# A change to a kernel

A Trainium2 kernel in raw Bass for eight cores. Each change is traced through the code before it is run; then its result is given, and at the end why.

## The inputs

From the reference program:

~~~python
kernel_name = 'mk_seq_preln_d1_jaxref_1024_4bc8af'
~~~

The reference program's inputs, by name, type and shape, before any split over the cores:

~~~text
L0_attn_x: float32 [4, 4096, 1024]
L0_attn_Wq: float32 [1024, 1024]
L0_attn_bq: float32 [1024]
L0_attn_Wk: float32 [1024, 1024]
L0_attn_bk: float32 [1024]
L0_attn_Wv: float32 [1024, 1024]
L0_attn_bv: float32 [1024]
L0_attn_Wo: float32 [1024, 1024]
L0_attn_bo: float32 [1024]
L0_ffn_wqkv: float32 [2, 1024, 1536]
L0_ffn_q_scale: float32 [2, 64]
L0_ffn_k_scale: float32 [2, 64]
L0_ffn_wo: float32 [2, 512, 1024]
L0_ffn_ln_g: float32 [2, 1024]
L0_ffn_ln_b: float32 [2, 1024]
L0_ffn_w1: float32 [2, 1024, 5460]
L0_ffn_b1: float32 [2, 5460]
L0_ffn_w2: float32 [2, 2730, 1024]
L0_ffn_b2: float32 [2, 1024]
~~~

## The kernel

This version passes the check below. Parts that the changes do not touch are left out, as marked.

~~~python
import numpy as np
import ml_dtypes
import contextlib
import dataclasses
import concourse.bass as bass
import concourse.mybir as mybir
from concourse.bass_utils import run_bass_kernel_spmd
from concourse.alu_op_type import AluOpType as OP
F32 = mybir.dt.float32
BF16 = mybir.dt.bfloat16
AF = mybir.ActivationFunctionType
AX = mybir.AxisListType.X
bfloat16 = ml_dtypes.bfloat16
B, T, DIM = 4, 4096, 1024
HEADS, HD = 8, 64
HID = 2730
NJ = 22
NEG = -30000.0
TINY = 1e-24
EPS = 1e-5
WIN = 2816
U0 = 508
NOWN = WIN - U0
HALF0 = 2308
NWT = WIN // 128
NXT = 32
GW = 384
NG = 6
RING = 1152
RW1 = 5
OTW = 392
T0 = (-508, 1280)
def kcol(u):
    return (u - 128) % RING
def vslot(u):
    return ((u - 128) % RING) // 128
@dataclasses.dataclass
class Step:
# ... lines 39 to 47 left out
    b0: int = 0
    b1: int = 0
    j0: int = 0
    j1: int = 0
@dataclasses.dataclass
class KvGroup:
# ... lines 54 to 56 left out
    qn: int
    qc: int
@dataclasses.dataclass
class AttTile:
# ... lines 61 to 65 left out
    nk: int
    qc: int
    mask: int
    mc: int
KVG = [KvGroup(0, 0, 128, 0, 0), KvGroup(0, 128, 384, 4, 0)]
# ... lines 71 to 74 left out
TILES = []
# ... lines 76 to 82 left out
NT = len(TILES)
GT = [[k for k in range(NT) if TILES[k].l == f // NG and TILES[k].g == f % NG] for f in range(2 * NG)]
GN = [sum(TILES[k].m for k in ks) for ks in GT]
def kv_jobs(kg):
    G = KVG[kg]
    return [(1, p) for p in range(4)] + ([(0, p) for p in range(4)] if G.qn else [])
# ... lines 89 to 97 left out
class Order:
    def __init__(self):
        self.steps, self.by, self.turn, self.count = [], {}, dict(a=0, t=0, v=0, b0=0, b1=0), {}
    def put(self, kind, **at):
        s = Step(kind, **at)
        s.n = self.count.get(kind, 0)
        self.count[kind] = s.n + 1
        holds = {"x": ("t" if s.i % 2 == 0 else "v",) if s.i < NWT else (), "f_tr": ("t",), "f_k": ("a",),
                 "f_v": ("a",), "f_r": ("a",), "f_a": ("a",), "f_b": ("a",), "os": ("a",), "ot": ("t",),
                 "ox2": ("b0", "b1"), "oy": ("v",), "kq": ("a",), "kr": ("t", "v"), "vp": ("a",), "S": ("a",),
                 "T": ("t",), "A": ("v",) if s.h == 0 else (), "wo": ("a",), "l2": ("a",), "w1": ("b0", "b1"),
                 "w2": ("b0",) if s.h == 0 else ("b1",), "xt": ("a",), "wx": ("a",)}.get(kind, ())
        if kind == "A" and s.h > 0:
            s.v = self.turn["v"] - 1
        for b in holds:
# ... lines 113 to 120 left out
            else:
                s.b1 = self.turn[b]
            self.turn[b] += 1
        self.steps.append(s)
# ... lines 125 to 171 left out
def kv_groups_of(f):
    return [0, 1, 2] if f == 0 else [8, 9] if f == 6 else [f + 2] if f < 6 else [f + 3]
# ... lines 174 to 190 left out
def a_part(f, left):
    out = []
    if f < 2 * NG:
        tail = []
        if f >= 0:
            at = GT[f][-1]
            tail = {0: [("wm", dict(i=at))], 2: [("l1", dict(i=at))], 4: [("ln", dict(i=at))],
                    5: [("l2", dict(i=at, g=f))]}
            if at + 1 < NT:
                tail[1] = [("xl", dict(i=at + 1))]
# ... lines 201 to 213 left out
    if f == NG:
        out += [("w2ld", dict(l=1)), ("b2ld", dict(l=1))]
    for j in range(NJ):
        n = NJ * f + j
        out.append(("w1", dict(l=f // NG, g=f, i=j)))
        if n + RW1 < 2 * NG * NJ:
            out.append(("w1l", dict(l=(n + RW1) // NJ // NG, i=n + RW1)))
    return out
def b_part(f):
# ... lines 223 to 225 left out
    slots = len(units) + 3 if units else 2 * (hi - lo)
    parts = [(n, j) for n in range(lo, hi) for j in range(NJ)]
    out, later, at_part, started = [], {}, 0, []
    if 0 <= nxt + 1 < 2 * NG:
# ... lines 230 to 234 left out
    def ffn(upto):
        nonlocal at_part
        while at_part < upto:
            n, j0 = parts[at_part]
            j1 = min(NJ, j0 + upto - at_part)
            if j0 == 0:
                if n + 2 < hi and not (n + 2 == hi - 1 and units):
# ... lines 242 to 247 left out
            else:
                out.append(("wp", dict(l=l, i=n, h=W2N[n][2], j0=j0, j1=j1)))
            if j1 == NJ:
                out.append(("we", dict(l=l, i=n)))
                out.append(("st", dict(l=l, i=n)))
# ... lines 253 to 255 left out
    def cast(n):
        return [("xc", dict(i=n)), ("xt", dict(i=n))]
    if nxt == 0:
        out.append(("xl", dict(i=0)))
    for k in range(slots):
# ... lines 261 to 278 left out
        if 0 <= k - 3 < len(units):
            at, h = units[k - 3]
            if h == HEADS - 1:
                out.append(("wo", dict(i=at)))
                if at != GT[nxt][-1]:
# ... lines 284 to 287 left out
                    later.setdefault(k + 2, []).append(("ln", dict(i=at)))
                    later.setdefault(k + 3, []).append(("l2", dict(i=at, g=nxt)))
                    if f >= 0 and at == GT[nxt][0]:
                        later.setdefault(k + 1, []).append(("rl", dict(i=hi - 1)))
# ... lines 292 to 297 left out
        for kind, at in piece:
# ... lines 299 to 304 left out
    for kind, at in part:
        o.put(kind, **at)
    for f in range(2 * NG):
        for kind, at in a_part(f, left):
            o.put(kind, **at)
        part, left = b_part(f)
        for kind, at in part:
# ... lines 312 to 314 left out
ORDER = whole_order()
STEPS, BY = ORDER.steps, ORDER.by
def key_pieces(tile):
    out, p, n = [], 0, 128 * tile.nk
    while p < n:
        w = min(n - p, RING - kcol(tile.k0 + p), 512 - p if p < 512 else n - p)
        out.append((p, kcol(tile.k0 + p), w))
        p += w
    return out
def mask_pieces(tile):
    if tile.mask == 4:
        return [(0, 128), (512, 128)]
    n = 128 * tile.nk
    return [(p, min(512, n - p)) for p in range(0, n, 512)]
def x2_no(i):
    return 16 * len([k for k in range(3, i + 1) if k % 8 == i % 8])
def xf_no(i):
    return 16 * len([k for k in range(3, i + 1) if k % 3 == i % 3])
def xin_no(i):
    return 16 * sum(3 if TILES[k].m == 4 else 2 for k in range(i % 2, i + 1, 2))
def v_last(l, g):
    of = [BY["vp", n].a for n in range(V0[KV0[l] + g + 1])]
    return [max(a for a in of if a % 2 == q) // 2 + 1 for q in range(2)]
def av_done(u):
    if u % HEADS == HEADS - 1:
        return 1, BY["A", u].v + 1
    return 0, 7 * (u // HEADS) + u % HEADS + 1
def _rotary_tables(t_abs):
# ... lines 343 to 348 left out
    sc = base[None, :] ** power[:, None]
    dup = lambda a: np.concatenate([a, a], axis=1)
    cos, sin, sc = dup(np.cos(fr)), dup(np.sin(fr)), dup(sc)
    sign = np.where(np.arange(HD) < 32, -1.0, 1.0)[None, :]
    tabs = [8.0 * cos * sc, 8.0 * sin * sc * sign, cos / sc, sin / sc * sign]
    return np.stack([np.tile(a.T, (2, 1)) for a in tabs], axis=1).astype(bfloat16)
def _masks(t0):
    r, c = np.arange(128)[:, None], np.arange(640)[None, :]
    out = []
    for i in range(5):
        bad = (c < r) | (c > r + 512) | (t0 + 128 * i + c < 0)
        out.append(np.where(bad, NEG, 0.0))
    q, k = U0 + np.arange(4)[:, None], 384 + np.arange(128)[None, :]
    mini = np.where((k > q) | (t0 + k < 0), NEG, 0.0)
    return np.concatenate(out, axis=1).astype(bfloat16), mini.astype(bfloat16)
# ... lines 364 to 385 left out
def _summary_columns(tok):
    out = np.zeros((NXT * 128, 64), np.float32)
    for r in range(NXT * 128):
        t = tok[r]
        if t == 0:
            out[r, 0] = 1.0
        elif 0 < t <= 4032:
            out[r, (t + 63) // 64] = 1.0 / 64
    return out.reshape(NXT, 128, 64).transpose(1, 0, 2).reshape(128, NXT * 64).astype(bfloat16)
def _prep_core(inp, b, s):
# ... lines 396 to 410 left out
    d = {
        "xs": xs.reshape(NXT, 128, DIM),
        "ind": _summary_columns(tok),
        "ident": np.eye(128, dtype=bfloat16),
        "blk1": (ii[:, None] // 64 == ii[None, :] // 64).astype(bfloat16),
        "swap": swap.astype(bfloat16),
# ... lines 417 to 428 left out
    for l in range(2):
# ... lines 430 to 432 left out
        d[f"qk{l}"] = np.ascontiguousarray(np.stack(
            [np.tile(np.asarray(inp[n][l]), 2) for n in ("L0_ffn_q_scale", "L0_ffn_k_scale")], axis=1))
        d[f"lgb{l}"] = np.concatenate([cols(inp["L0_ffn_ln_g"][l]), cols(inp["L0_ffn_ln_b"][l])], axis=1)
        w1, b1 = np.asarray(inp["L0_ffn_w1"][l]), np.asarray(inp["L0_ffn_b1"][l])
        pad = np.zeros((2, DIM, NJ * 128), np.float32)
        pad[0, :, :HID], pad[1, :, :HID] = w1[:, HID:], w1[:, :HID]
        d[f"w1_{l}"] = np.ascontiguousarray(
            pad.reshape(2, 8, 128, NJ, 128).transpose(3, 2, 0, 1, 4).reshape(NJ, 128, 2048))
        bp = np.zeros((2, NJ * 128), np.float32)
        bp[0, :HID], bp[1, :HID] = b1[HID:], b1[:HID]
        d[f"b1_{l}"] = np.concatenate([cols(bp[0]), cols(bp[1])], axis=1)
        w2 = np.zeros((NJ * 128, DIM), np.float32)
        w2[:HID] = np.asarray(inp["L0_ffn_w2"][l])
        d[f"w2_{l}"] = np.ascontiguousarray(w2.reshape(NJ, 128, DIM).transpose(1, 0, 2))
        d[f"b2_{l}"] = np.asarray(inp["L0_ffn_b2"][l]).reshape(1, DIM)
    return d
def build_program():
    nc = bass.Bass("TRN2", target_bir_lowering=False)
    es = contextlib.ExitStack()
    def din(name, shape, dt=F32):
        return nc.dram_tensor(name, list(shape), dt, kind="ExternalInput").ap()
    xs_d = din("xs", [NXT, 128, DIM])
    ind_d = din("ind", [128, NXT * 64], BF16)
    ident_d = din("ident", [128, 128], BF16)
    blk1_d = din("blk1", [128, 128], BF16)
    swap_d = din("swap", [128, 128], BF16)
# ... lines 459 to 471 left out
    qk_d = [din(f"qk{l}", [128, 2]) for l in range(2)]
    lgb_d = [din(f"lgb{l}", [128, 16]) for l in range(2)]
    w1_d = [din(f"w1_{l}", [NJ, 128, 2048]) for l in range(2)]
    b1_d = [din(f"b1_{l}", [128, 44]) for l in range(2)]
    w2_d = [din(f"w2_{l}", [128, NJ, DIM]) for l in range(2)]
    b2_d = [din(f"b2_{l}", [1, DIM]) for l in range(2)]
    out_d = nc.dram_tensor("out", [NOWN, DIM], F32, kind="ExternalOutput").ap()
    def dsp(name, shape, dt=F32):
        return nc.dram_tensor(name, list(shape), dt, kind="Internal").ap()
# ... lines 481 to 484 left out
    xT_d = [dsp(f"xT_sp{l}", [8, 128, WIN + 1], BF16) for l in range(2)]
    w1b_d = [dsp(f"w1b_sp{l}", [NJ, 128, 2048], BF16) for l in range(2)]
    w2b_d = dsp("w2b_sp", [128, NJ, DIM], BF16)
    def sem(name):
        return es.enter_context(nc.semaphore(name))
    with es:
        def sbt(name, shape, dt, at=es):
            return at.enter_context(nc.sbuf_tensor(name, list(shape), dt))[:]
        ident = sbt("identb", [128, 128], BF16)
        blk1 = sbt("blk1b", [128, 128], BF16)
        swapm = sbt("swapb", [128, 128], BF16)
# ... lines 496 to 500 left out
        qk = [sbt(f"qkb{l}", [128, 2], F32) for l in range(2)]
        lgb = [sbt(f"lgbb{l}", [128, 16], F32) for l in range(2)]
        b1 = [sbt(f"b1b{l}", [128, 44], F32) for l in range(2)]
        sta = sbt("sta", [128, 16], F32)
        bst = sbt("bst", [128, 24], F32)
# ... lines 506 to 537 left out
        e1.close()
        w2s = sbt("w2s", [128, NJ * DIM], BF16)
        kr = sbt("kring", [128, 4 * RING], BF16)
        vr = sbt("vring", [128, 9 * 512], BF16)
# ... lines 542 to 553 left out
        xin = [sbt(f"xin{i}", [128, DIM], F32) for i in range(2)]
        hn = sbt("hn", [128, DIM], BF16)
        hT = sbt("hT", [128, 8 * 388], BF16)
        ms = sbt("ms", [128, NJ * 388], BF16)
        gl = [sbt(f"gl{i}", [128, 388], BF16) for i in range(2)]
        w1r = [sbt(f"w1r{i}", [128, 2048], BF16) for i in range(RW1)]
        rs = [sbt(f"rs{i}", [128, 512], F32) for i in range(4)]
        x2l = [sbt(f"x2l{i}", [128, 512], F32) for i in range(2)]
        x1b = [sbt(f"x1b{i}", [128, 512], BF16) for i in range(2)]
        x1t = [sbt(f"x1t{i}", [128, 512], BF16) for i in range(2)]
        b2b = sbt("b2b", [128, DIM], F32)
        xtl = x2l[0][0:1, :]
        pg = es.enter_context(nc.psum_tensor("pg", [128, 1024], F32))[:]
        pa = [es.enter_context(nc.psum_tensor(f"pa{i}", [128, 1024], F32))[:] for i in range(2)]
        ptb = es.enter_context(nc.psum_tensor("pt", [128, 1024], BF16))[:]
        pv = es.enter_context(nc.psum_tensor("pv", [128, 512], F32))[:]
        ptf, pvb = ptb.bitcast(F32), pv.bitcast(BF16)
        pab = [pa[i].bitcast(BF16) for i in range(2)]
        full_a, free_a = [sem("full_a0"), sem("full_a1")], [sem("free_a0"), sem("free_a1")]
        full_t, free_t = sem("full_t"), sem("free_t")
        full_v, free_v = sem("full_v"), sem("free_v")
        full_b = [sem("full_b0"), sem("full_b1")]
        free_b = [sem("free_b0"), sem("free_b1")]
        s_c0, s_c1, s_zf = sem("const_first"), sem("const"), sem("zero_fill")
        s_x = [sem(f"x_in{i}") for i in range(6)]
        s_fw = [sem(f"fold_w{i}") for i in range(4)]
        s_mk = [sem(f"mask_rows{i}") for i in range(6)]
        s_xo = [sem(f"xo_in{i}") for i in range(8)]
        s_x2s = [sem(f"x2_out{i}") for i in range(8)]
        s_xfs = [sem(f"xf_out{i}") for i in range(3)]
        s_arow = sem("bias_row")
        s_xts = [sem(f"xT_out{i}") for i in range(2)]
        s_w1c = [sem(f"w1_cast{i}") for i in range(8)]
        s_w1c1 = sem("w1_cast_second")
        s_wq, s_wo, s_w2, s_b2 = sem("wqkv_in"), sem("wo_in"), sem("w2_in"), sem("b2_in")
        s_w1 = [sem(f"w1_in{i}") for i in range(RW1)]
        s_w2c, s_w2b = sem("w2_cast_second"), sem("w2_in_second")
        s_xtl, s_tw, s_tail = sem("tail_in"), sem("tail_add"), sem("tail_out")
        s_xT, s_rot = sem("xT_in"), sem("rot_in")
        s_xin = [sem(f"xin_in{i}") for i in range(2)]
        s_ms = [sem(f"mid_out{i}") for i in range(2)]
        s_rl = [sem(f"rs_in{i}") for i in range(4)]
        s_x2l = [sem(f"x2_in{i}") for i in range(2)]
        s_rst = [sem(f"rs_out{i}") for i in range(4)]
        s_x1s = [sem(f"x1T_out{i}") for i in range(2)]
        s_init = sem("init")
        s_st, s_ln, s_rstd, s_xn, s_pi = (sem(nm) for nm in ("x_stat", "x_ln", "x_rstd", "x_norm", "x_sum"))
        s_sumd, s_suma = sem("summ_dve"), sem("summ_act")
        s_ra, s_oe, s_on = sem("xo_bias"), sem("o_exp"), sem("o_norm")
        s_ost, s_oln, s_ors, s_oap, s_ozc, s_oc = (sem(nm) for nm in (
            "o_stat", "o_ln", "o_rstd", "o_apply", "o_edge", "o_cast"))
        s_ph = sem("phase")
        s_kd, s_rnd = sem("k_done"), sem("rn_done")
        s_mx, s_nrm, s_av = sem("s_max"), sem("s_norm"), sem("av_done")
        s_lst, s_lln, s_lrs, s_lap = (sem(nm) for nm in ("h_stat", "h_ln", "h_rstd", "h_apply"))
        s_rad0, s_rad, s_xc = sem("rs_b2"), sem("rs_add"), sem("x1_cast")
        def slot_a(a):
            return pa[a % 2], a // 2
        N_C0, N_C1 = 2, 16
        def mask_of(tile, p, w):
            if tile.mask == 5:
                return minit[0:4, p:p + w]
            lo = 640 * tile.mask + tile.mc + p
            return maskt[:, lo:lo + w]
        def own(u):
            return u - U0
        def sync_program(sy):
            sy.dma_start(out=ident, in_=ident_d).then_inc(s_c0, 16)
            sy.dma_start(out=xr[0], in_=xs_d[0]).then_inc(s_x[0], 16)
            sy.dma_start(out=ind, in_=ind_d).then_inc(s_c0, 16)
            for s in STEPS:
                k, i, n, l = s.kind, s.i, s.n, s.l
                if k == "x":
                    if 0 < i < 5:
                        sy.dma_start(out=xr[i], in_=xs_d[i]).then_inc(s_x[i], 16)
                    j = i + 5
                    if j < NXT:
                        if j >= 6:
                            sy.wait_ge(s_xn, j - 5)
                        sy.dma_start(out=xr[j % 6], in_=xs_d[j]).then_inc(s_x[j % 6], 16)
                    if i == 8:
                        for dst, src in ((blk1, blk1_d), (swapm, swap_d), (maskt, masks_d), (minit, mini_d), (zc, zc_d),
                                         (oleft, oleft_d), (qk[0], qk_d[0]), (qk[1], qk_d[1]), (lgb[0], lgb_d[0]),
                                         (lgb[1], lgb_d[1]), (b1[0], b1_d[0]), (b1[1], b1_d[1]), (bqf, bq_d),
                                         (bkf, bk_d), (bvf, bv_d), (bob, bo_d[0:1, :].partition_broadcast(128))):
                            sy.dma_start(out=dst, in_=src).then_inc(s_c1, 16)
                        sy.dma_start(out=xT_d[0][:, :, 0:1].rearrange("c p u -> p c u"),
                                     in_=zerob_d[:, :, 0:1], allow_slow_non_contiguous=True).then_inc(s_zf, 16)
                        sy.dma_start(out=xT_d[1][:, :, 384:509].rearrange("c p u -> p c u"),
                                     in_=zerob_d).then_inc(s_zf, 16)
                elif k == "ph":
                    sy.wait_ge(s_ph, i + 1)
                elif k == "oxl":
                    if i == 0:
                        for old in (BY["f_k", 0].a, BY["f_v", 0].a):
                            sy.wait_ge(full_a[old % 2], old // 2 + 1)
                    if i >= 8:
                        sy.wait_ge(s_oap, i - 7)
# ... lines 652 to 663 left out
                elif k == "w1l":
                    if i >= RW1:
                        sy.wait_ge(full_b[1], BY["w1", i - RW1].b1 + 1)
                    j = i % NJ
                    if l == 0:
                        sy.wait_ge(s_w1c[j // 3], 16)
# ... lines 670 to 672 left out
                elif k == "kvl":
                    G = KVG[s.g]
# ... lines 675 to 694 left out
                elif k == "xl":
                    X = TILES[i]
# ... lines 697 to 722 left out
                elif k == "w2ld" and l == 1:
                    sy.wait_ge(full_b[1], BY["w2", W2N0[NG] - 1].b1 + 1)
                    sy.wait_ge(s_w2c, 128)
                    for c in range(2):
# ... lines 727 to 729 left out
                elif k == "rl":
                    f, at, hf = W2N[i]
                    X = TILES[at]
# ... lines 733 to 745 left out
                elif k == "rx":
                    f, at, hf = W2N[i]
                    X = TILES[at]
# ... lines 749 to 754 left out
        def gpsimd_program(gp):
            gp.memset(eps, EPS)
            gp.memset(tiny, TINY).then_inc(s_init, 1)
            for s in STEPS:
# ... lines 759 to 768 left out
                elif k == "ph":
# ... lines 770 to 773 left out
                    for q in range(2):
                        gp.wait_ge(s_xts[q], 16 * (NWT // 2))
                    gp.memset(phc, 0.0).then_inc(s_ph, 1)
                elif k == "wqld":
                    if l == 0:
# ... lines 779 to 793 left out
                elif k == "w1c":
                    j0, j1 = 3 * i, min(3 * i + 3, NJ)
                    gp.dma_start(out=w1b_d[l][j0:j1], in_=w1_d[l][j0:j1]).then_inc(s_w1c[i] if l == 0 else s_w1c1, 16)
                elif k == "w2c":
                    j0, j1 = 3 * i, min(3 * i + 3, NJ)
                    gp.dma_start(out=w2b_d[:, j0:j1, :], in_=w2_d[1][:, j0:j1, :]).then_inc(s_w2c, 16)
                elif k == "ora":
# ... lines 801 to 818 left out
                elif k == "wm":
                    X, W = TILES[i], BY["wo", i]
# ... lines 821 to 844 left out
                elif k == "st":
                    f, at, hf = W2N[i]
                    X, W = TILES[at], BY["w2", i]
                    gp.wait_ge(free_b[hf], (W.b1 if hf else W.b0) + 1)
                    dst = x1_d if X.l == 0 else out_d
                    gp.dma_start(out=dst[own(X.q0):own(X.q0) + X.m, 512 * hf:512 * hf + 512],
                                 in_=rs[i % 4][0:X.m, :]).then_inc(s_rst[i % 4], 16)
                elif k == "xt":
                    f, at, hf = W2N[i]
                    X = TILES[at]
# ... lines 855 to 861 left out
        def tensor_program(t):
            t.wait_ge(s_c0, 16 * N_C0)
            for s in STEPS:
                k, i, n, l = s.kind, s.i, s.n, s.l
                ps, a = slot_a(s.a)
                if k == "x":
                    t.wait_ge(s_xn, i + 1)
                    if i < NWT:
# ... lines 870 to 873 left out
                        for c in range(8):
                            mm = t.transpose(dst[:, 128 * c:128 * c + 128], xn[i % 4][:, 128 * c:128 * c + 128], ident)
                        mm.then_inc(full, 1)
                    for hf in range(2):
# ... lines 878 to 880 left out
                elif k == "f_tr":
# ... lines 882 to 884 left out
                    for c in range(8):
                        mm = t.transpose(ptb[:, 64 * c:64 * c + 64], summ[0:64, 128 * c:128 * c + 128],
                                         ident[0:64, 0:64])
                    mm.then_inc(full_t, 1)
                elif k in ("f_k", "f_v"):
# ... lines 890 to 922 left out
                elif k == "ph":
                    t.wait_ge(s_ph, i + 1)
                elif k == "os":
                    if i == 0:
# ... lines 927 to 941 left out
                elif k == "ot":
                    t.wait_ge(s_on, i + 1)
                    t.wait_ge(free_t, s.t)
                    for c in range(8):
                        mm = t.transpose(ptb[:, 128 * c:128 * c + 128], po[i % 3][:, 128 * c:128 * c + 128], ident)
                    mm.then_inc(full_t, 1)
                elif k == "ox2":
                    t.wait_ge(free_t, BY["ot", i].t + 1)
                    for hf in range(2):
                        turn = s.b1 if hf else s.b0
                        if turn > 0:
                            t.wait_ge(free_b[hf], turn)
                        for c in range(8):
                            mm = t.matmul(pg[:, 512 * hf:512 * hf + 512], pto[i % 2][:, 128 * c:128 * c + 128],
                                          Bw[:, DIM * c + 512 * hf:DIM * c + 512 * hf + 512],
                                          start=(c == 0), stop=(c == 7))
                        mm.then_inc(full_b[hf], 1)
                elif k == "oy":
                    t.wait_ge(s_oc, i + 1)
                    t.wait_ge(free_v, s.v)
                    for c in range(8):
                        mm = t.transpose(pvb[:, 128 * c:128 * c + 128], xfb[i % 2][:, 128 * c:128 * c + 128], ident)
                    mm.then_inc(full_v, 1)
                elif k == "kq":
                    G = KVG[s.g]
# ... lines 967 to 976 left out
                elif k == "kr":
                    J, G = BY["kq", n], KVG[s.g]
# ... lines 979 to 990 left out
                elif k == "S":
# ... lines 992 to 995 left out
                    t.wait_ge(free_a[s.a % 2], a)
                    q0 = 388 * (h // 2) + (X.qc if X.m == 128 else 0)
                    for p, kc, w in key_pieces(X):
                        kc += RING * (h // 2)
                        t.matmul(ps[0:X.m, p:p + w], qb[ro:ro + 64, q0:q0 + X.m], kr[ro:ro + 64, kc:kc + w],
                                 start=(p % 512 == 0), stop=False, tile_position=(ro, 0))
                    for p, w in mask_pieces(X):
                        mm = t.matmul(ps[0:X.m, p:p + w], ident[0:X.m, 0:X.m], mask_of(X, p, w),
                                      start=False, stop=True)
                    mm.then_inc(full_a[s.a % 2], 1)
                elif k == "T":
                    X = TILES[i]
                    t.wait_ge(s_nrm, n + 1)
                    t.wait_ge(free_t, s.t)
                    for j in range(X.nk):
                        mm = t.transpose(ptb[:, 128 * j:128 * j + X.m], pr[n % 3][0:X.m, 128 * j:128 * j + 128],
                                         ident[0:X.m, 0:X.m])
                    mm.then_inc(full_t, 1)
                elif k == "A":
                    X, h = TILES[i], s.h
                    ro = 64 * (h % 2)
                    t.wait_ge(free_t, BY["T", n].t + 1)
                    if h == 0:
                        for q, no in enumerate(v_last(X.l, X.g)):
                            t.wait_ge(free_a[q], no)
                        t.wait_ge(free_v, s.v)
                    for j in range(X.nk):
                        v0 = 512 * vslot(X.k0 + 128 * j) + 64 * h
                        mm = t.matmul(pv[ro:ro + 64, 128 * (h // 2):128 * (h // 2) + X.m], vr[:, v0:v0 + 64],
                                      pT[n % 2][:, 128 * j:128 * j + X.m], start=(j == 0), stop=(j == X.nk - 1),
                                      tile_position=(0, ro))
                    if h == HEADS - 1:
                        mm.then_inc(full_v, 1)
                    else:
                        mm.then_inc(s_av, 1)
                elif k == "wo":
                    X, V = TILES[i], BY["A", HEADS * i]
                    t.wait_ge(free_v, V.v + 1)
                    t.wait_ge(s_wo, 16 * (X.l + 1))
                    t.wait_ge(free_a[s.a % 2], a)
                    for hf in range(2):
                        for p in range(4):
                            c0 = OTW * p + X.qc + 1 - hf
                            mm = t.matmul(ps[0:X.m, 512 * hf:512 * hf + 512], oT[:, c0:c0 + X.m],
                                          wo[:, DIM * p + 512 * hf:DIM * p + 512 * hf + 512],
                                          start=(p == 0), stop=(p == 3))
                    mm.then_inc(full_a[s.a % 2], 1)
                elif k == "wx":
                    t.wait_ge(free_a[s.a % 2], a)
                    for p in range(4):
                        c0 = OTW * p + 4 + GW
                        mm = t.matmul(ps[0:1, 0:512], oT[:, c0:c0 + 1], wo[:, DIM * p + 512:DIM * p + 1024],
                                      start=(p == 0), stop=(p == 3))
                    mm.then_inc(full_a[s.a % 2], 1)
                elif k == "l2":
                    X = TILES[i]
                    t.wait_ge(s_lap, i + 1)
                    t.wait_ge(free_a[s.a % 2], a)
                    pb = pab[s.a % 2]
                    for c in range(8):
                        mm = t.transpose(pb[:, 128 * c:128 * c + X.m], hn[0:X.m, 128 * c:128 * c + 128],
                                         ident[0:X.m, 0:X.m])
                    mm.then_inc(full_a[s.a % 2], 1)
                elif k == "w1":
                    w = GN[s.g]
                    c0 = 0 if TILES[GT[s.g][0]].m == 4 else 4
                    t.wait_ge(s_w1[n % RW1], 16 * (n // RW1 + 1))
                    if i == 0:
                        old = BY["l2", GT[s.g][-1]].a
                        t.wait_ge(free_a[old % 2], old // 2 + 1)
                    for q in range(2):
                        turn = s.b1 if q else s.b0
                        t.wait_ge(free_b[q], turn)
                        for c in range(8):
                            mm = t.matmul(pg[:, 512 * q:512 * q + w], w1r[n % RW1][:, 1024 * q + 128 * c:1024 * q + 128 * c + 128],
                                          hT[:, 388 * c + c0:388 * c + c0 + w], start=(c == 0), stop=(c == 7))
                        mm.then_inc(full_b[q], 1)
                elif k in ("w2", "wp"):
                    f, at, hf = W2N[i]
                    X = TILES[at]
                    q0 = X.qc
                    if k == "w2" and i == W2N0[f]:
                        t.wait_ge(free_b[1], BY["w1", NJ * f + NJ - 1].b1 + 1)
                        t.wait_ge(s_w2b if l else s_w2, 32)
                    if k == "w2":
                        t.wait_ge(free_b[hf], s.b1 if hf else s.b0)
                    for j in range(s.j0, s.j1):
                        mm = t.matmul(pg[0:X.m, 512 * hf:512 * hf + 512], ms[:, 388 * j + q0:388 * j + q0 + X.m],
                                      w2s[:, DIM * j + 512 * hf:DIM * j + 512 * hf + 512],
                                      start=(j == 0), stop=(j == NJ - 1))
                    if s.j1 == NJ:
                        mm.then_inc(full_b[hf], 1)
                elif k == "xt":
                    f, at, hf = W2N[i]
                    m = TILES[at].m
                    t.wait_ge(s_xc, i + 1)
                    t.wait_ge(free_a[s.a % 2], a)
                    pb = pab[s.a % 2]
                    for c in range(4):
                        mm = t.transpose(pb[:, 128 * c:128 * c + m], x1b[i % 2][0:m, 128 * c:128 * c + 128],
                                         ident[0:m, 0:m])
                    mm.then_inc(full_a[s.a % 2], 1)
        def scalar_program(sc):
            def rstd(st, m, ln_sem, ln_no, done):
                sc.activation(out=st[0:m, 2:3], in_=st[0:m, 1:2], func=AF.Ln, bias=eps[0:m, :]).then_inc(ln_sem, 1)
                sc.wait_ge(ln_sem, ln_no)
                sc.activation(out=st[0:m, 3:4], in_=st[0:m, 2:3], func=AF.Exp, scale=-0.5).then_inc(done, 1)
            sc.preload_act_table_set("natural_log_exp_and_others")
            sc.wait_ge(s_init, 1)
            gelu_set = False
            for s in STEPS:
                k, i, n, l = s.kind, s.i, s.n, s.l
                ps, a = slot_a(s.a)
                if gelu_set and k in ("kr", "S", "l1"):
                    sc.preload_act_table_set("natural_log_exp_and_others")
                    gelu_set = False
                if not gelu_set and k == "w1":
                    sc.preload_act_table_set("gelu_and_others")
                    gelu_set = True
# ... lines 1115 to 1117 left out
                elif k == "xe":
                    X = BY["x", i]
# ... lines 1120 to 1128 left out
                elif k == "f_v":
                    sc.wait_ge(s_c1, 16 * N_C1)
                    sc.wait_ge(full_a[s.a % 2], a + 1)
                    for p in range(8):
                        for hh in (0, 64):
                            ev = sc.activation(out=VTb[hh:hh + 64, 128 * p + hh:128 * p + hh + 64],
                                               in_=ps[hh:hh + 64, 64 * p:64 * p + 64], func=AF.Identity,
                                               bias=bvf[hh:hh + 64, p:p + 1])
                    ev.then_inc(free_a[s.a % 2], 1)
                elif k in ("f_a", "f_b") and i % 2 == 0:
                    sc.wait_ge(full_a[s.a % 2], a + 1)
                    dst = Aw if k == "f_a" else Bw
                    sc.copy(out=dst[:, DIM * i:DIM * i + DIM], in_=ps).then_inc(free_a[s.a % 2], 1)
                elif k == "ph":
                    sc.wait_ge(s_ph, i + 1)
                elif k == "oe":
                    S = BY["os", i].a
                    sc.wait_ge(free_a[S % 2], S // 2 + 1)
                    if i >= 3:
                        sc.wait_ge(full_t, BY["ot", i - 3].t + 1)
                    sc.activation(out=po[i % 3], in_=se[i % 2], func=AF.Exp).then_inc(s_oe, 1)
                elif k == "ot":
                    sc.wait_ge(full_t, s.t + 1)
                    if i >= 2:
                        sc.wait_ge(full_b[1], BY["ox2", i - 2].b1 + 1)
                    sc.copy(out=pto[i % 2], in_=ptb).then_inc(free_t, 1)
                elif k == "or":
# ... lines 1156 to 1167 left out
                elif k == "kq":
                    G = KVG[s.g]
                    w = G.wd if s.h else G.qn
                    sc.wait_ge(full_a[s.a % 2], a + 1)
                    if n >= 2:
                        sc.wait_ge(full_t, BY["kr", n - 2].t + 1)
                        sc.wait_ge(s_kd, n - 1)
                    sc.activation(out=sq[n % 2][:, 0:w], in_=ps[:, 0:w], func=AF.Square)
                    sc.activation(out=raw[n % 2][:, 0:w], in_=ps[:, 0:w], func=AF.Identity,
                                  scale=qk[G.l][:, s.h:s.h + 1]).then_inc(free_a[s.a % 2], 1)
                elif k == "kr":
                    G = KVG[s.g]
                    w = G.wd if s.h else G.qn
                    sc.wait_ge(full_t, s.t + 1)
                    if n >= 2:
                        sc.wait_ge(s_kd, n - 1)
                    sc.activation(out=rn[n % 2][:, 0:w], in_=ptf[:, 0:w], func=AF.Ln, bias=tiny).then_inc(free_t, 1)
                    sc.wait_ge(free_t, s.t + 1)
                    sc.activation(out=rn[n % 2][:, 0:w], in_=rn[n % 2][:, 0:w], func=AF.Exp,
                                  scale=-0.5).then_inc(s_rnd, 1)
                elif k == "vp":
                    sc.wait_ge(full_a[s.a % 2], a + 1)
                    v0 = 512 * vslot(KVG[s.g].u0 + 128 * i)
                    sc.copy(out=vr[:, v0:v0 + 512], in_=ps[:, 0:512]).then_inc(free_a[s.a % 2], 1)
                elif k == "S":
                    X = TILES[i]
                    m, w = X.m, 128 * X.nk
                    sc.wait_ge(s_mx, n + 1)
                    if n >= 3:
                        sc.wait_ge(full_t, BY["T", n - 3].t + 1)
                    sc.activation(out=pr[n % 3][0:m, 0:w], in_=ps[0:m, 0:w], func=AF.Exp,
                                  bias=ng[0:m, n % 4:n % 4 + 1],
                                  accum_out=ng[0:m, 4 + n % 4:5 + n % 4]).then_inc(free_a[s.a % 2], 1)
                elif k == "C" and n % 2 == 0:
                    X = TILES[i]
                    sc.wait_ge(full_t, BY["T", n].t + 1)
                    if n >= 2:
                        which, no = av_done(n - 2)
                        sc.wait_ge(full_v if which else s_av, no)
                    pick = lambda tt: tt.rearrange("p (j q) -> p j q", q=128)[:, 0:X.nk, 0:X.m]
                    sc.copy(out=pick(pT[0]), in_=pick(ptb)).then_inc(free_t, 1)
                elif k == "l1":
                    m = TILES[i].m
                    sc.wait_ge(s_lst, i + 1)
                    rstd(sta[:, 4 * (i % 4):4 * (i % 4) + 4], m, s_lln, i + 1, s_lrs)
                elif k == "w1":
                    w = GN[s.g]
                    sc.wait_ge(full_b[0], s.b0 + 1)
                    if n >= 2:
                        sc.wait_ge(free_b[1], BY["w1", n - 2].b1 + 1)
                    sc.activation(out=gl[n % 2][:, 0:w], in_=pg[:, 0:w], func=AF.Gelu,
                                  bias=b1[l][:, i:i + 1]).then_inc(free_b[0], 1)
                elif k == "xc":
                    f, at, hf = W2N[i]
                    m, W = TILES[at].m, BY["w2", i]
                    sc.wait_ge(free_b[hf], (W.b1 if hf else W.b0) + 1)
                    if i >= 2:
                        old = BY["xt", i - 2].a
                        sc.wait_ge(full_a[old % 2], old // 2 + 1)
                    sc.copy(out=x1b[i % 2][0:m, :], in_=rs[i % 4][0:m, :]).then_inc(s_xc, 1)
                elif k == "xt":
                    f, at, hf = W2N[i]
                    m = TILES[at].m
                    sc.wait_ge(full_a[s.a % 2], a + 1)
                    if i >= 2:
                        sc.wait_ge(s_x1s[i % 2], 16 * (i // 2))
                    pick = lambda tt: tt.rearrange("p (c u) -> p c u", u=128)[:, 0:4, 0:m]
                    sc.copy(out=pick(x1t[i % 2]), in_=pick(pab[s.a % 2])).then_inc(free_a[s.a % 2], 1)
        def vector_program(v):
            def stats(first, second, st, done, m=128):
                v.bn_stats(out=bst[0:m, 0:6], in_=first)
                v.bn_stats(out=bst[0:m, 6:12], in_=second)
                v.drain()
                v.bn_aggr(out=st[0:m, 0:2], in_=bst[0:m, 0:12].rearrange("p (k s) -> p k s", k=2)).then_inc(done, 1)
            heads = lambda tt: tt.rearrange("p (h c) -> p h c", c=64)
            per_head = lambda col: col.unsqueeze(2).broadcast_to([128, 16, 64])
            v.memset(KTb, 0.0)
            v.memset(VTb, 0.0)
            for s in STEPS:
                k, i, n, l = s.kind, s.i, s.n, s.l
                ps, a = slot_a(s.a)
                if k == "x":
                    v.wait_ge(s_x[i % 6], 16 * (i // 6 + 1))
                    if i >= 4:
                        v.wait_ge(s_xn, i - 3)
                    x = xr[i % 6]
                    if i > 0:
                        v.wait_ge(s_st, i)
                    stats(x[:, 0:512], x[:, 512:1024], sta[:, 4 * (i % 4):4 * (i % 4) + 4], s_st)
                elif k == "xa":
                    st = sta[:, 4 * (i % 4):4 * (i % 4) + 4]
                    v.wait_ge(s_rstd, i + 1)
                    if i >= 4:
                        v.wait_ge(s_pi, i - 3)
                    v.tensor_scalar(out=xn[i % 4], in0=xr[i % 6], scalar1=st[:, 0:1], scalar2=st[:, 3:4],
                                    op0=OP.subtract, op1=OP.mult).then_inc(s_xn, 1)
                elif k == "f_sum":
                    v.wait_ge(s_pi, NXT)
                    v.tensor_copy(out=summ[:, 0:512], in_=pg[0:64, 0:512]).then_inc(s_sumd, 1)
# ... lines 1267 to 1271 left out
                elif k == "f_k":
                    v.wait_ge(full_a[s.a % 2], a + 1)
                    for p in range(8):
                        for hh in (0, 64):
                            ev = v.tensor_scalar(out=KTb[hh:hh + 64, 128 * p + hh:128 * p + hh + 64],
                                                 in0=ps[hh:hh + 64, 64 * p:64 * p + 64],
                                                 scalar1=bkf[hh:hh + 64, p:p + 1], scalar2=0.125,
                                                 op0=OP.add, op1=OP.mult)
                    ev.then_inc(free_a[s.a % 2], 1)
                elif k == "f_r":
                    v.wait_ge(full_a[s.a % 2], a + 1)
# ... lines 1283 to 1288 left out
                elif k == "ph":
                    v.wait_ge(s_ph, i + 1)
                elif k == "os":
                    nm = nmo[:, 64 * (i % 2):64 * (i % 2) + 16]
# ... lines 1293 to 1322 left out
                elif k == "ox2":
                    v.wait_ge(s_ra, i + 1)
                    x = x2r[i % 8]
                    for hf in range(2):
                        v.wait_ge(full_b[hf], (s.b1 if hf else s.b0) + 1)
                        v.tensor_tensor(out=x[:, 512 * hf:512 * hf + 512], in0=pg[:, 512 * hf:512 * hf + 512],
                                        in1=x[:, 512 * hf:512 * hf + 512], op=OP.add).then_inc(free_b[hf], 1)
# ... lines 1330 to 1333 left out
                elif k == "kr":
                    J, G = BY["kq", n], KVG[s.g]
# ... lines 1336 to 1351 left out
                    else:
                        qc = 388 * i + (G.qc if G.qn == GW else 0)
                        dst = qb[:, qc:qc + w]
                    v.tensor_tensor(out=dst, in0=A, in1=rn[n % 2][:, 0:w], op=OP.mult).then_inc(s_kd, 1)
                elif k == "S":
                    X = TILES[i]
# ... lines 1358 to 1361 left out
                elif k == "N":
                    X = TILES[i]
                    m, w = X.m, 128 * X.nk
                    rz = ng[0:m, 8 + n % 4:9 + n % 4]
                    S = BY["S", n].a
# ... lines 1367 to 1371 left out
                elif k == "C" and n % 2 == 1:
                    X = TILES[i]
# ... lines 1374 to 1379 left out
                elif k == "wo":
                    X, V = TILES[i], BY["A", HEADS * i]
                    v.wait_ge(full_v, V.v + 1)
                    if n > 0:
                        old = BY["wo", n - 1].a
                        v.wait_ge(full_a[old % 2], old // 2 + 1)
                    oc = oT.rearrange("p (j u) -> p j u", u=OTW)
                    if i == 0:
                        v.memset(oc[:, :, 0:1], 0.0)
                    if X.qc == 4 and X.g > 0:
                        v.tensor_copy(out=oc[:, :, 4:5], in_=oc[:, :, 4 + GW:5 + GW])
                    v.tensor_copy(out=oc[:, :, 1 + X.qc:1 + X.qc + X.m],
                                  in_=pv.rearrange("p (j q) -> p j q", q=128)[:, :, 0:X.m]).then_inc(free_v, 1)
                elif k == "wm":
                    X, W = TILES[i], BY["wo", i]
                    pw = slot_a(W.a)[0]
                    v.wait_ge(full_a[W.a % 2], W.a // 2 + 1)
                    v.wait_ge(s_xin[i % 2], xin_no(i))
                    v.tensor_tensor(out=xin[i % 2][0:X.m, :], in0=pw[0:X.m, :], in1=xin[i % 2][0:X.m, :],
                                    op=OP.add).then_inc(free_a[W.a % 2], 1)
                elif k == "wx":
                    v.wait_ge(full_a[s.a % 2], a + 1)
                    v.wait_ge(s_xtl, 16 * (l + 1))
                    v.tensor_tensor(out=xtl, in0=ps[0:1, 0:512], in1=xtl, op=OP.add).then_inc(s_tw, 1)
                    v.wait_ge(s_tw, l + 1)
                    v.memset(phc, 0.0).then_inc(free_a[s.a % 2], 1)
                elif k == "l1":
                    m, W = TILES[i].m, BY["wo", i]
                    v.wait_ge(free_a[W.a % 2], W.a // 2 + 1)
                    if i > 0:
                        v.wait_ge(s_lst, i)
                    if i >= 4:
                        v.wait_ge(s_lap, i - 3)
                    stats(xin[i % 2][0:m, 0:512], xin[i % 2][0:m, 512:1024], sta[:, 4 * (i % 4):4 * (i % 4) + 4],
                          s_lst, m)
                elif k == "ln":
                    m, st = TILES[i].m, sta[:, 4 * (i % 4):4 * (i % 4) + 4]
                    v.wait_ge(s_lrs, i + 1)
                    if i > 0:
                        old = BY["l2", i - 1].a
                        v.wait_ge(full_a[old % 2], old // 2 + 1)
                    v.tensor_scalar(out=hn[0:m, :], in0=xin[i % 2][0:m, :], scalar1=st[0:m, 0:1], scalar2=st[0:m, 3:4],
                                    op0=OP.subtract, op1=OP.mult).then_inc(s_lap, 1)
                elif k == "l2":
                    X = TILES[i]
                    qc = X.qc
                    v.wait_ge(full_a[s.a % 2], a + 1)
                    if s.g > 0:
                        v.wait_ge(full_b[1], BY["w1", NJ * s.g - 1].b1 + 1)
                    for c in range(8):
                        ev = v.tensor_scalar(out=hT[:, 388 * c + qc:388 * c + qc + X.m],
                                             in0=pab[s.a % 2][:, 128 * c:128 * c + X.m], scalar1=lgb[X.l][:, c:c + 1],
                                             scalar2=lgb[X.l][:, 8 + c:9 + c], op0=OP.mult, op1=OP.add)
                    ev.then_inc(free_a[s.a % 2], 1)
                elif k == "w1":
                    w = GN[s.g]
                    v.wait_ge(free_b[0], s.b0 + 1)
                    v.wait_ge(full_b[1], s.b1 + 1)
                    c0 = 388 * i + (0 if TILES[GT[s.g][0]].m == 4 else 4)
                    v.scalar_tensor_tensor(out=ms[:, c0:c0 + w], in0=pg[:, 512:512 + w],
                                           scalar=b1[l][:, NJ + i:NJ + i + 1], in1=gl[n % 2][:, 0:w],
                                           op0=OP.add, op1=OP.mult).then_inc(free_b[1], 1)
                elif k == "we":
                    f, at, hf = W2N[i]
                    m, W = TILES[at].m, BY["w2", i]
                    v.wait_ge(full_b[hf], (W.b1 if hf else W.b0) + 1)
                    v.wait_ge(s_rad, i + 1)
                    v.tensor_tensor(out=rs[i % 4][0:m, :], in0=pg[0:m, 512 * hf:512 * hf + 512],
                                    in1=rs[i % 4][0:m, :], op=OP.add).then_inc(free_b[hf], 1)
        with nc.Block() as block:
            block.sync(sync_program)
            block.gpsimd(gpsimd_program)
            block.tensor(tensor_program)
            block.scalar(scalar_program)
            block.vector(vector_program)
    return nc
def core_slice(o, c):
    if c % 2 == 0:
        return o, c // 2, slice(0, HALF0)
    return o[HALF0 - U0 - T0[1] :], c // 2, slice(HALF0, T)
def kernel(**inputs):
    nc = build_program()
    in_maps = [_prep_core(inputs, c // 2, c % 2) for c in range(8)]
    res = run_bass_kernel_spmd(nc, in_maps, core_ids=list(range(8)))
    out = np.zeros((B, T, DIM), np.float32)
    for c in range(8):
        rows, b, place = core_slice(res.results[c]["out"], c)
        out[b, place, :] = rows
    return out
~~~

## The check

Each version is built for the chip and then run in the instruction-level simulator with its race detector on. The run must end, and the outputs must be finite and agree with the reference within bounds. A version can fail by a data race, a semaphore race, a deadlock, NaN or inf, wrong values, a read of memory that it has not written, or a refusal by the build. The simulator fills memory that was never written with NaN and refuses most reads of bytes that still belong to an earlier tile.

## Change 1, to the kernel above

~~~diff
--- before.py
+++ after.py
@@ -602,7 +602,7 @@
         s_ra, s_oe, s_on = sem("xo_bias"), sem("o_exp"), sem("o_norm")
         s_ost, s_oln, s_ors, s_oap, s_ozc, s_oc = (sem(nm) for nm in (
             "o_stat", "o_ln", "o_rstd", "o_apply", "o_edge", "o_cast"))
-        s_ph = sem("phase")
+        s_ph, s_hT = sem("phase"), sem("hT_half")
         s_kd, s_rnd = sem("k_done"), sem("rn_done")
         s_mx, s_nrm, s_av = sem("s_max"), sem("s_norm"), sem("av_done")
         s_lst, s_lln, s_lrs, s_lap = (sem(nm) for nm in ("h_stat", "h_ln", "h_rstd", "h_apply"))
@@ -1217,6 +1217,19 @@
                         sc.wait_ge(free_b[1], BY["w1", n - 2].b1 + 1)
                     sc.activation(out=gl[n % 2][:, 0:w], in_=pg[:, 0:w], func=AF.Gelu,
                                   bias=b1[l][:, i:i + 1]).then_inc(free_b[0], 1)
+                elif k == "l2":
+                    X = TILES[i]
+                    qc = X.qc
+                    sc.wait_ge(full_a[s.a % 2], a + 1)
+                    if s.g > 0:
+                        sc.wait_ge(full_b[1], BY["w1", NJ * s.g - 1].b1 + 1)
+                    for c in range(4, 8):
+                        if c == 7:
+                            sc.wait_ge(s_hT, i + 1)
+                        ev = sc.activation(out=hT[:, 388 * c + qc:388 * c + qc + X.m],
+                                           in_=pab[s.a % 2][:, 128 * c:128 * c + X.m], func=AF.Identity,
+                                           scale=lgb[X.l][:, c:c + 1], bias=lgb[X.l][:, 8 + c:9 + c])
+                    ev.then_inc(free_a[s.a % 2], 1)
                 elif k == "xc":
                     f, at, hf = W2N[i]
                     m, W = TILES[at].m, BY["w2", i]
@@ -1426,11 +1439,11 @@
                     v.wait_ge(full_a[s.a % 2], a + 1)
                     if s.g > 0:
                         v.wait_ge(full_b[1], BY["w1", NJ * s.g - 1].b1 + 1)
-                    for c in range(8):
+                    for c in range(4):
                         ev = v.tensor_scalar(out=hT[:, 388 * c + qc:388 * c + qc + X.m],
                                              in0=pab[s.a % 2][:, 128 * c:128 * c + X.m], scalar1=lgb[X.l][:, c:c + 1],
                                              scalar2=lgb[X.l][:, 8 + c:9 + c], op0=OP.mult, op1=OP.add)
-                    ev.then_inc(free_a[s.a % 2], 1)
+                    ev.then_inc(s_hT, 1)
                 elif k == "w1":
                     w = GN[s.g]
                     v.wait_ge(free_b[0], s.b0 + 1)
~~~

### Trace

1. Hunks in order.
   - Hunk 1 adds semaphore `s_hT` beside `s_ph`.
   - Hunk 2 adds an `l2` branch to `scalar_program`. It waits on `full_a` and `full_b[1]`, reads `pab[s.a % 2]` for c = 4..7, and writes `hT` for c = 4..7. It waits on `s_hT` before c = 7, and c = 7 increments `free_a`.
   - Hunk 3 cuts the vector `l2` loop to c = 0..3 and replaces its `free_a` increment with one on `s_hT`.

2. Semaphore budget. The printed declarations come to about 124 names, so one more stays far below the 256 that the Trainium skill's overview gives. `s_hT` is created in the same `es` context before any engine program runs.

3. Operands of the new activation. `in_` is a bf16 PSUM read, `out` is bf16 in SBUF, and `scale` and `bias` are fp32 `[128, 1]` columns of `lgb`. `kq` already passes an AP scale and `f_v` an AP bias. ACTIVATE computes func(scale*in + bias), so the result is in * g + b, the same as the old mult-then-add. `lgb` is loaded under `s_c1`, and scalar has met `sc.wait_ge(s_c1, 16 * N_C1)` in `f_v` long before, with 16 loads counted. That closes the legality and the first read of `lgb`.

4. Table set. Is Identity usable whichever set is active? The new step falls after `l1` of its tile and before the next `w1`, with `gelu_set` False. The Trainium skill's ScalarE page says the cheap functions sit in every set as filler and puts identity in the cheapest precision class, so no reload is needed. Values do not change beyond rounding.

5. `free_a` counting. Before, each `l2` turn gave one increment, from vector. Now it gives one, from scalar at c = 7. For tile i = 0 scalar waits `s_hT >= 1`; vector's c = 3 of tile 0 makes it 1. For tile i the value is i + 1, with one increment per `l2` step in tile order. Only vector increments `s_hT`. The next user of that `pa` half waits `free_a[s.a % 2] >= a`, so turns of one half cannot overlap and no foreign increment can meet the wait early.

6. Can `w1` read an unfinished `hT`? PE waits `t.wait_ge(free_a[old % 2], old // 2 + 1)` for the last `l2` of the group. That increment is scalar's c = 7, which follows c = 4..6 on a FIFO engine and follows vector's c = 3 through `s_hT`. Earlier tiles of the group come earlier on both queues. All eight blocks are covered.

7. Overwriting `hT` while the previous group is still multiplied. For s.g = 1 scalar waits `full_b[1]` for `BY["w1", 21]`, the last `w1` of group 0; for s.g = 11 it waits for `w1` number 241. Matmuls complete in program order, so this covers both q halves. Vector keeps its own copy of the wait.

8. Deadlock. Scalar's `l2` needs the PE transposes, which need `s_lap` from vector `ln`, which needs `s_lrs` from scalar `l1` of the same tile, an earlier step. `s_hT` needs vector's `l2` of the same step, which waits on PE only. Every wait of the `l2` step points to an earlier step or to another engine's part of the same one, and vector's `l2` never waits on scalar's `l2`. `a_part` and `b_part` are partly left out, but the printed pieces place `l1`, `ln`, `l2` in that order. No cycle is seen.

9. Does anything hidden depend on vector being the one to free the slot? `ln` waits `full_a` of the previous `l2`, not `free_a`. Reuse of `pa` passes through `free_a`, which now implies vector's end through `s_hT`. The removed increment takes no ordering with it.

10. PSUM placement. `pa[q]` is `[128, 1024]` F32, 4096 bytes per partition, two banks. The transposes write `pb[:, 128 * c:128 * c + X.m]` in bf16. Block c starts at byte 256 * c: c = 0 at 0, c = 3 at 768, c = 4 at 1024, c = 7 ends at 2048 for m = 128. All eight blocks therefore lie in bytes 0..2047, the first bank of that half. Splitting at c = 4 is a split inside one bank, not between two.

11. Are the two readers ordered? Both engines leave on the same event, `full_a[s.a % 2] >= a + 1`. Vector then reads c = 0..3. Scalar reads c = 4, 5, 6 with no wait, and only c = 7 waits on `s_hT`. So three scalar reads and four vector reads of one bank, on all four quadrants when m = 128, have no edge between them. For an m = 4 tile the transposed width is 4 columns, but all 128 partitions are still read, in the same bank. This repeats at every `l2` step.

12. Does read against read matter? The bytes are disjoint and nothing is written, so an address-only view would see no hazard. The Trainium skill's PSUM page says that any pairing of two different engines on one bank and quadrant collides, ScalarE read with VectorE read included and disjoint columns included, with mostly wrong data for the readers. It asks for guarding by bank and quadrant.

13. Comparison with other splits. `w1` gives scalar `pg[:, 0:w]` and vector `pg[:, 512:512 + w]`, two different banks. `C` gives one head's whole transposed block to one engine, by the parity of n. `S` puts the scalar read behind `s_mx`. The new split is the only printed place where both engines read one bank unordered.

14. Weighing. Counts, `hT` ordering, tables and liveness close. What remains is the unordered ACT and DVE access to the first bank of `pa[s.a % 2]`, open from the first `l2` on. Both engines are released by one semaphore, so overlap is the expected schedule. The forecast is a PSUM bank conflict between scalar's c = 4..6 and vector's c = 0..3. The residual doubt is whether the detector counts two reads of disjoint bytes.

Verdict before the run: it fails with a data race (chance of passing: 30 in 100).

### Result

The version failed with a data race.

~~~text
PsumBankConflict: PSUM bank conflict (core 0): DVE READ(pa1) and the earlier Activation READ(pa1) both use PSUM bank 4, partitions 0-31, and nothing orders them: the earlier instruction is Activation instruction #353 and engine DVE is only synchronized with Activation instructions through #351.
Prior Instruction I-20549 : ACT Activation out=[dt.bfloat16@hT_set+1552:[[3104, 128], [1, 4]]] in=[dt.bfloat16@pa1_set+512:[[2048, 128], [1, 4]], dt.float32@lgbb0_set+12:[[16, 128], [1, 1]], dt.float32@lgbb0_set+4:[[16, 128], [1, 1]], 0] func=ActivationFunctionType.Identity 
Current Instruction I-25535 : DVE TensorScalarPtr out=[dt.bfloat16@hT_set:[[3104, 128], [1, 4]]] in=[dt.bfloat16@pa1_set:[[2048, 128], [1, 4]], dt.float32@lgbb0_set:[[16, 128], [1, 1]], dt.float32@lgbb0_set+8:[[16, 128], [1, 1]]] op0=AluOpType.mult reverse0=False op1=AluOpType.add reverse1=False apply_transpose=False is_tensor_scalar_addr=False is_scalar_tensor_tensor=False is_tensor_tensor_scan=False negate_second_output=False 
~~~

## Trying a fix

Step 11 found it. Activation #353 is c = 4, `pa1` element 512; the DVE instruction is c = 0, element 0. Both lie in bank 4. Step 10's placement must change: blocks 4 to 7 belong in the half's second bank, which keeps both engines concurrent.

~~~diff
--- before.py
+++ after.py
@@ -1054,5 +1054,6 @@
                     pb = pab[s.a % 2]
                     for c in range(8):
-                        mm = t.transpose(pb[:, 128 * c:128 * c + X.m], hn[0:X.m, 128 * c:128 * c + 128],
+                        p0 = 128 * c + 512 * (c // 4)
+                        mm = t.transpose(pb[:, p0:p0 + X.m], hn[0:X.m, 128 * c:128 * c + 128],
                                          ident[0:X.m, 0:X.m])
                     mm.then_inc(full_a[s.a % 2], 1)
@@ -1228,5 +1229,5 @@
                             sc.wait_ge(s_hT, i + 1)
                         ev = sc.activation(out=hT[:, 388 * c + qc:388 * c + qc + X.m],
-                                           in_=pab[s.a % 2][:, 128 * c:128 * c + X.m], func=AF.Identity,
+                                           in_=pab[s.a % 2][:, 128 * c + 512:128 * c + 512 + X.m], func=AF.Identity,
                                            scale=lgb[X.l][:, c:c + 1], bias=lgb[X.l][:, 8 + c:9 + c])
                     ev.then_inc(free_a[s.a % 2], 1)
~~~

Block 4 now starts at bf16 column 1024, byte 2048, and block 7 ends at column 1536 of 2048. Vector reads only the first bank and scalar only the second. The turn already owns both banks, and `free_a` still follows both engines through `s_hT`, so no count or space total changes. The remaining risk is a fault elsewhere that the first conflict hid, such as an ordering in a left-out part; the printed waits show none. Chance of passing: 90 in 100.

The patched version passed the check.

The run confirms that the new placement clears the conflict and that values, waits and liveness hold; the patched version was not run on a chip. The patch cures the fault: in `l2`, scalar reads columns 1024 and up, vector only the first bank. No wait was added, and the split and the overlap of the two engines are kept. Both hunks belong together and were tested together. The printed code shows no other place to mend.

## Why change 1 failed

Two engines may not use one PSUM bank and quadrant at once unless something orders them, read against read and disjoint bytes included. The rule comes from the message and from the PSUM page named in step 12. Before the change, vector alone read the transposed blocks, and `full_a` and `free_a` ordered it against the other users of that half. By that page, a chip overlapping these reads raises `PSUM_COLLISION` and mostly returns wrong data; not run.

The trace in hindsight. The forecast was right, and for the right cause: steps 10 and 11 hold and decide the case. The message settles step 14's doubt: the detector does count two reads of disjoint bytes. Its bank number fits the declarations, with `pg` in banks 0-1, `pa0` in 2-3 and `pa1` in 4-5.

Recounted: 124 semaphores before the change, 16 constant loads, `w1` numbers 21 and 241. Step 8 leaned on order in the partly left-out `a_part` and `b_part`; the pass of the patched version supports its no-deadlock finding.

To carry over. When a loop that evacuates PSUM is split between ScalarE and VectorE, work out each block's byte offset and partitions and check that the two halves lie in different 2 KiB banks or in different 32-partition quadrants, or that a wait orders every cross-engine pair, since disjoint bytes and read-only access do not help.
